# A change to a kernel

A Trainium2 kernel in Tile for eight cores. Each change is traced through the code before it is run; then its result is given, and at the end why.

## The inputs

From the reference program:

~~~python
kernel_name = 'mk_adj_resnorm_d4_adj_r2_7f3ae9'
~~~

The reference program's inputs, by name, type and shape, before any split over the cores:

~~~text
x: bfloat16 [8, 1500, 64]
adj: bfloat16 [8, 1500, 1500]
L0_gnn_kernel: bfloat16 [4, 64, 16]
L0_gnn_attention_kernel: bfloat16 [4, 64, 16]
L0_gnn_attention_kernel_2: bfloat16 [4, 64, 16]
L0_gnn_bias: bfloat16 [1, 1, 4, 16]
L2_gnn_weight: bfloat16 [64, 64]
L2_gnn_bias: bfloat16 [64]
~~~

## The kernel

This version passes the check below.

~~~python
import numpy as np
import concourse.bass as bass
import concourse.tile as tile
from concourse import mybir
from concourse.kernels.custom_comms.mesh import tile_mesh_allgather_device
F32 = mybir.dt.float32
BF16 = mybir.dt.bfloat16
F16 = mybir.dt.float16
ALU = mybir.AluOpType
ACT = mybir.ActivationFunctionType
AX = mybir.AxisListType
ET = mybir.EngineType
P = 125
T = 12
N = P * T
C = 3
TC = T // C
CW = P * TC
W = CW + 4
H = 4
D = 16
F = 64
BIG = 2048.0
EPS = 1e-5
GROUPS = [list(range(8))]
ACT_EVERY = 7
def input_shard_spec():
    m = ("core_a", "core_b", "hbm")
    return {"x": (m, None, None), "adj": (m, None, None)}
def kernel(tc, ins, outs):
    nc = tc.nc
    x_in, a_in, out = ins["x"], ins["adj"], outs[0]
    ident_np = np.zeros((P, 128), np.float32)
    ident_np[np.arange(P), np.arange(P)] = 1.0
    ident_d = nc.inline_tensor(ident_np, name="ident_c")
    with tc.sbuf_pool(name="const", bufs=1) as cp, tc.sbuf_pool(name="big", bufs=1) as bp:
        xb = cp.tile([P, T, F], BF16, name="xb")
        nc.sync.dma_start(out=xb[:].rearrange("p (c k) f -> p c k f", c=C), in_=x_in[0].rearrange("(c p k) f -> p c k f", c=C, k=TC))
        idf = cp.tile([P, 128], F32, name="idf")
        nc.gpsimd.dma_start(out=idf[:], in_=ident_d[:, :])
        kst = cp.tile([F, 3, H, D], BF16, name="kst")
        for i, nm in enumerate(("L0_gnn_attention_kernel", "L0_gnn_attention_kernel_2", "L0_gnn_kernel")):
            nc.scalar.dma_start(out=kst[:, i], in_=ins[nm].rearrange("h f d -> f h d"))
        an = []
        for t in range(T):
            a_t = bp.tile([P, N], BF16, name=f"an{t}")
            c, k = divmod(t, TC)
            nc.sync.dma_start(out=a_t[:], in_=a_in[0].rearrange("(c p k) j -> c k p j", c=C, k=TC)[c, k])
            an.append(a_t)
        bias0 = cp.tile([P, F], BF16, name="bias0")
        nc.sync.dma_start(out=bias0[:], in_=ins["L0_gnn_bias"].rearrange("a b h d -> (a b) (h d)").broadcast_to([P, F]))
        ww = cp.tile([128, F], BF16, name="ww")
        nc.sync.dma_start(out=ww[0:64], in_=ins["L2_gnn_weight"][:, :])
        nc.sync.dma_start(out=ww[64:128], in_=ins["L2_gnn_weight"][:, :])
        bias2 = cp.tile([P, F], BF16, name="bias2")
        nc.sync.dma_start(out=bias2[:], in_=ins["L2_gnn_bias"].rearrange("(a f) -> a f", a=1).broadcast_to([P, F]))
        kq = cp.tile([F, 2, H, 32], BF16, name="kq")
        nc.vector.memset(kq[:], 0.0)
        idb = cp.tile([P, 128], BF16, name="idb")
        nc.vector.tensor_copy(out=idb[:], in_=idf[:])
        id4 = cp.tile([P, 128], F16, name="id4")
        nc.vector.tensor_scalar(out=id4[:], in0=idf[:], scalar1=4.0, scalar2=None, op0=ALU.mult)
        nc.vector.tensor_copy(out=kq[:, :, :, 0:D], in_=kst[:, 0:2])
        epst = cp.tile([128, 1], F32, name="epst")
        nc.vector.memset(epst[:], EPS)
        mhalf = cp.tile([P, TC], F32, name="mhalf")
        nc.gpsimd.memset(mhalf[:], -0.5)
        fs = cp.tile([128, N + 4], F16, name="fs")
        fo = cp.tile([128, N + 4], F16, name="fo")
        ft = cp.tile([P, T, H, D + 1], F16, name="ft")
        xt = cp.tile([F, N], BF16, name="xt")
        nc.gpsimd.memset(fs[:, N:N + 4], 0.0)
        nc.gpsimd.memset(fo[:, N:N + 4], 0.0)
        nc.gpsimd.memset(ft[:, :, :, D:D + 1], 1.0)
        at, mt = [], []
        for c in range(C):
            a_c = bp.tile([P, T, W], BF16, name=f"at{c}")
            nc.gpsimd.memset(a_c[:, :, CW:W], 0.0)
            at.append(a_c)
            m_c = bp.tile([P, T, W], F16, name=f"mt{c}")
            nc.gpsimd.memset(m_c[:, :, CW:W], 0.0)
            mt.append(m_c)
        x0f = cp.tile([P, T, F], F32, name="x0f")
        x0h = cp.tile([P, T, F + 1], F16, name="x0h")
        nc.gpsimd.memset(x0h[:, :, F:F + 1], 1.0)
        dummy = cp.tile([P, 1], F32, name="dummy")
        def bc(ap, n):
            return ap.unsqueeze(2).to_broadcast([P, n, F])
        def layernorm(pool, y, n, o16, o32, tag, light=False):
            ve = nc.gpsimd if light else nc.vector
            s1 = pool.tile([P, n], F32, name="s1" + tag)
            nc.vector.reduce_sum(out=s1[:], in_=y, axis=AX.X)
            sq = pool.tile([P, n, F], F32, name="sq" + tag)
            if light:
                nc.gpsimd.tensor_tensor(out=sq[:], in0=y, in1=y, op=ALU.mult)
            else:
                nc.scalar.activation(out=sq[:], in_=y, func=ACT.Square)
            s2 = pool.tile([P, n], F32, name="s2" + tag)
            nc.vector.reduce_sum(out=s2[:], in_=sq[:], axis=AX.X)
            nm = pool.tile([P, n], F32, name="nm" + tag)
            ve.tensor_scalar(out=nm[:], in0=s1[:], scalar1=-1.0 / F, scalar2=0.0, op0=ALU.mult, op1=ALU.add)
            v = pool.tile([P, n], F32, name="v" + tag)
            ve.tensor_tensor(out=v[:], in0=s1[:], in1=nm[:], op=ALU.mult)
            ve.tensor_tensor(out=v[:], in0=v[:], in1=s2[:], op=ALU.add)
            rs = pool.tile([P, n], F32, name="rs" + tag)
            if light:
                nc.gpsimd.tensor_scalar(out=v[:], in0=v[:], scalar1=1.0 / F, scalar2=EPS, op0=ALU.mult, op1=ALU.add)
                nc.gpsimd.tensor_tensor(out=rs[:], in0=v[:], in1=mhalf[:, 0:n], op=ALU.pow)
            else:
                nc.scalar.activation(out=rs[:], in_=v[:], func=ACT.Sqrt, scale=1.0 / F, bias=epst[0:P])
                nc.vector.reciprocal(out=rs[:], in_=rs[:])
            yc = pool.tile([P, n, F], F32, name="yc" + tag)
            nc.gpsimd.tensor_tensor(out=yc[:], in0=y, in1=bc(nm[:], n), op=ALU.add)
            ve.tensor_tensor(out=o16, in0=yc[:], in1=bc(rs[:], n), op=ALU.mult)
            if o32 is not None:
                nc.gpsimd.tensor_tensor(out=o32, in0=yc[:], in1=bc(rs[:], n), op=ALU.mult)
        with tc.psum_pool(name="pm", bufs=1) as pm, tc.psum_pool(name="ps", bufs=6) as psp, \
                tc.sbuf_pool(name="wk", bufs=4) as wk, tc.sbuf_pool(name="we", bufs=8) as we, tc.sbuf_pool(name="lnp", bufs=2) as lnp:
            def flip(c, k, g, tp):
                t = c * TC + k
                for b in range(6):
                    cj, kj = divmod(6 * g + b, TC)
                    src = an[t][:].rearrange("i (c p k) -> i c k p", c=C, k=TC)[:, cj, kj, :]
                    nc.tensor.transpose(tp[:, b, 0:P], src, idb[:, 0:P])
            for g in range(3):
                tp = psp.tile([F, 4, 126], BF16, name="sc")
                for k in range(4):
                    nc.tensor.transpose(tp[:, k, 0:P], xb[:, 4 * g + k], idb[:, 0:P])
                nc.vector.tensor_copy(out=xt[:, g * CW:(g + 1) * CW].rearrange("f (k p) -> f k p", k=4), in_=tp[:, :, 0:P])
            for g in range(3):
                for i, dst in ((1, fo), (0, fs)):
                    pp = psp.tile([128, CW], F32, name="sc")
                    nc.tensor.matmul(pp[:], lhsT=kq[:, i].rearrange("f h d -> f (h d)"), rhs=xt[:, g * CW:(g + 1) * CW], start=True, stop=True)
                    nc.scalar.copy(out=dst[:, g * CW:(g + 1) * CW], in_=pp[:])
            for g in range(3):
                pp = psp.tile([P, 4, H, D], F32, name="sc")
                for k in range(4):
                    u = 4 * g + k
                    nc.tensor.matmul(pp[:, k].rearrange("p h d -> p (h d)"), lhsT=xt[:, u * P:(u + 1) * P], rhs=kst[:, 2].rearrange("f h d -> f (h d)"), start=True, stop=True)
                nc.vector.tensor_copy(out=ft[:, 4 * g:4 * g + 4, :, 0:D], in_=pp[:])
            for k in range(TC):
                for g in range(2):
                    tp = psp.tile([P, 6, 126], BF16, name="sc")
                    flip(0, k, g, tp)
                    us, ks = slice(6 * g, 6 * g + 6), slice(k * P, (k + 1) * P)
                    nc.scalar.copy(out=at[0][:, us, ks], in_=tp[:, :, 0:P])
                    nc.vector.tensor_scalar(out=mt[0][:, us, ks], in0=tp[:, :, 0:P], scalar1=BIG, scalar2=-BIG, op0=ALU.mult, op1=ALU.add)
            units = [(c, u, h) for c in range(C) for u in range(T) for h in range(H)]
            groups = [units[i:i + 3] for i in range(0, len(units), 3)]
            GPC = len(groups) // C
            sct, rt, et, accs = {}, {}, {}, {}
            def on_act(q):
                return q % ACT_EVERY == ACT_EVERY - 1
            def scores(gi):
                for un in groups[gi]:
                    c, u, h = un
                    sc = psp.tile([128, 512], F32, name="sc")
                    sct[un] = sc
                    nc.tensor.matmul(sc[:, 0:W], lhsT=fo[32 * h:32 * h + 32, u * P:u * P + 128], rhs=fs[32 * h:32 * h + 32, c * CW:c * CW + W], start=True, stop=False, skip_group_check=True)
            def lrelu(un, q):
                c, u, h = un
                sc = sct[un]
                if on_act(q):
                    r = wk.tile([P, W], F16, name="r")
                    nc.scalar.activation(out=r[:], in_=sc[0:P, 0:W], func=ACT.Relu)
                    rt[un] = r
                else:
                    r = wk.tile([P, W], F16, name="r")
                    nc.vector.scalar_tensor_tensor(out=r[:], in0=sc[0:P, 0:W], scalar=0.0, in1=mt[c][:, u, :], op0=ALU.max, op1=ALU.add)
                    rt[un] = r
            def expo(un, q):
                c, u, h = un
                sc = sct[un]
                nc.tensor.matmul(sc[:, 0:W], lhsT=id4[:], rhs=rt[un][:], start=False, stop=True, skip_group_check=True)
                e = we.tile([P, W], BF16, name="e")
                if on_act(q):
                    e0 = wk.tile([P, W], BF16, name="e0")
                    nc.scalar.activation(out=e0[:], in_=sc[0:P, 0:W], func=ACT.Exp, scale=0.05)
                    nc.gpsimd.tensor_tensor(out=e[:], in0=e0[:], in1=at[c][:, u, :], op=ALU.mult)
                else:
                    nc.scalar.activation(out=e[:], in_=sc[0:P, 0:W], func=ACT.Exp, scale=0.05)
                et[un] = e
            def attend(un):
                c, u, h = un
                if c not in accs:
                    accs[c] = pm.tile([128, TC, H, D + 1], F32, name="acc")
                for k in range(TC):
                    nc.tensor.matmul(accs[c][:, k, h, :], lhsT=et[un][:, k * P:k * P + 128], rhs=ft[:, u, h, :], start=(u == 0 and h == 0 and k == 0), stop=(u == T - 1), skip_group_check=True)
            misc = {}
            def flips(c, s):
                k, g, hf = s // 4, (s // 2) % 2, s % 2
                if hf == 0:
                    misc[0] = pm.tile([P, 6, 126], BF16, name="misc")
                tp = misc[0]
                t = c * TC + k
                for b in range(3 * hf, 3 * hf + 3):
                    cj, kj = divmod(6 * g + b, TC)
                    src = an[t][:].rearrange("i (c p k) -> i c k p", c=C, k=TC)[:, cj, kj, :]
                    nc.tensor.transpose(tp[:, b, 0:P], src, idb[:, 0:P])
                if hf == 1:
                    us, ks = slice(6 * g, 6 * g + 6), slice(k * P, (k + 1) * P)
                    nc.vector.tensor_copy(out=at[c][:, us, ks], in_=tp[:, :, 0:P])
                    nc.gpsimd.tensor_scalar(out=mt[c][:, us, ks], in0=at[c][:, us, ks], scalar1=BIG, scalar2=-BIG, op0=ALU.mult, op1=ALU.add)
            def finish(c):
                last = c == C - 1
                ve = nc.vector if last else nc.gpsimd
                a = lnp.tile([P, TC, H, D + 1], F32, name="a")
                nc.scalar.copy(out=a[:], in_=accs[c][0:P])
                if last:
                    nc.scalar.activation(out=dummy[:], in_=a[:, 0, 0, 0:1], func=ACT.Sqrt, scale=0.0, bias=epst[0:P])
                den = lnp.tile([P, TC, H], F32, name="den")
                dv = a[:, :, :, D:D + 1].rearrange("p k h o -> p k (h o)")
                ve.tensor_scalar(out=den[:], in0=dv, scalar1=0.0, scalar2=1.0, op0=ALU.is_equal, op1=ALU.mult)
                ve.tensor_tensor(out=den[:], in0=den[:], in1=dv, op=ALU.add)
                nc.vector.reciprocal(out=den[:], in_=den[:])
                y = lnp.tile([P, TC, H, D], F32, name="y0")
                ve.tensor_tensor(out=y[:], in0=a[:, :, :, 0:D], in1=den[:].unsqueeze(3).to_broadcast([P, TC, H, D]), op=ALU.mult)
                y3 = y[:].rearrange("p k h d -> p k (h d)")
                xs = slice(c * TC, (c + 1) * TC)
                ve.tensor_tensor(out=y3, in0=y3, in1=bias0[:].unsqueeze(1).to_broadcast([P, TC, F]), op=ALU.add)
                if last:
                    nc.vector.scalar_tensor_tensor(out=y3, in0=y3, scalar=0.0, in1=xb[:, xs, :], op0=ALU.max, op1=ALU.add)
                else:
                    nc.gpsimd.tensor_scalar(out=y3, in0=y3, scalar1=0.0, scalar2=1.0, op0=ALU.max, op1=ALU.mult)
                    nc.gpsimd.tensor_tensor(out=y3, in0=y3, in1=xb[:, xs, :], op=ALU.add)
                layernorm(lnp, y3, TC, x0h[:, xs, 0:F], x0f[:, xs, :], "a", light=not last)
            with tc.manual_schedule(engines={ET.PE}):
                scores(0)
                pend = []
                for gi, grp in enumerate(groups):
                    q0 = 3 * gi
                    c = grp[0][0]
                    lrelu(grp[0], q0)
                    if gi > 0:
                        expo(groups[gi - 1][2], q0 - 1)
                        attend(groups[gi - 1][0])
                    lrelu(grp[1], q0 + 1)
                    expo(grp[0], q0)
                    if gi > 0:
                        attend(groups[gi - 1][1])
                    if gi + 1 < len(groups):
                        scores(gi + 1)
                    lrelu(grp[2], q0 + 2)
                    expo(grp[1], q0 + 1)
                    if gi > 0:
                        attend(groups[gi - 1][2])
                        if gi % GPC == 0:
                            finish(c - 1)
                    if c + 1 < C:
                        flips(c + 1, gi % GPC)
                lastg = groups[-1]
                expo(lastg[2], 3 * len(groups) - 1)
                for un in lastg:
                    attend(un)
            finish(C - 1)
        with tc.psum_pool(name="pl", bufs=1) as pl, tc.sbuf_pool(name="l1", bufs=1) as lp:
            HT = T // 2
            def stat(t, u):
                k = t % TC
                return at[t // TC][:, u, k * P:k * P + 128]
            a1 = [pl.tile([128, HT, F + 1], F32, name=f"a1_{i}") for i in range(2)]
            for u in range(T):
                for t in range(T):
                    nc.tensor.matmul(a1[t // HT][:, t % HT, :], lhsT=stat(t, u), rhs=x0h[:, u, :], start=(u == 0 and t % HT == 0), stop=(u == T - 1), skip_group_check=True)
            x1f = lp.tile([P, T, F], F32, name="x1f")
            x1h = lp.tile([P, T, F], F16, name="x1h")
            xbb = lp.tile([P, T, F], F32, name="xbb")
            for i in range(2):
                sl = slice(i * HT, (i + 1) * HT)
                dn = lp.tile([P, HT], F32, name=f"dn{i}")
                dz = lp.tile([P, HT], F32, name=f"dz{i}")
                nc.vector.tensor_scalar(out=dn[:], in0=a1[i][0:P, :, F], scalar1=1.0, scalar2=None, op0=ALU.add)
                nc.vector.tensor_scalar(out=dz[:], in0=dn[:], scalar1=0.0, scalar2=1.2e-38, op0=ALU.is_equal, op1=ALU.mult)
                nc.vector.tensor_add(out=dn[:], in0=dn[:], in1=dz[:])
                nc.vector.reciprocal(out=dn[:], in_=dn[:])
                y = lp.tile([P, HT, F], F32, name=f"y1{i}")
                nc.vector.tensor_tensor(out=y[:], in0=a1[i][0:P, :, 0:F], in1=x0f[:, sl], op=ALU.add)
                nc.vector.tensor_tensor(out=y[:], in0=y[:], in1=bc(dn[:], HT), op=ALU.mult)
                nc.vector.tensor_tensor(out=y[:], in0=y[:], in1=x0f[:, sl], op=ALU.add)
                layernorm(lp, y[:], HT, x1h[:, sl], x1f[:, sl], f"b{i}")
                nc.gpsimd.tensor_tensor(out=xbb[:, sl], in0=x1f[:, sl], in1=bias2[:].unsqueeze(1).to_broadcast([P, HT, F]), op=ALU.add)
            agg = lp.tile([128, N + 4], F16, name="agg")
            nc.gpsimd.memset(agg[:, N:N + 4], 0.0)
            a2 = [pl.tile([128, CW], F32, name=f"a2_{c}") for c in range(C)]
            for u in range(T):
                q = 64 * (u % 2)
                for c in range(C):
                    nc.tensor.matmul(a2[c][q:q + 64, :], lhsT=x1h[:, u, :], rhs=at[c][:, u, 0:CW], start=(u < 2), stop=(u >= T - 2), skip_group_check=True)
            for c in range(C):
                if c == 1:
                    nc.vector.tensor_copy(out=agg[:, c * CW:(c + 1) * CW], in_=a2[c][:])
                else:
                    nc.scalar.copy(out=agg[:, c * CW:(c + 1) * CW], in_=a2[c][:])
            o2 = [pl.tile([128, HT, F], F32, name=f"a1_{i}") for i in range(2)]
            x2f = lp.tile([P, T, F], F32, name="x2f")
            x2h = lp.tile([P, T, F], F16, name="x2h")
            for t in range(T):
                nc.tensor.matmul(o2[t // HT][:, t % HT, :], lhsT=agg[:, t * P:t * P + 128], rhs=ww[:], start=True, stop=True, skip_group_check=True)
            for i in range(2):
                sl = slice(i * HT, (i + 1) * HT)
                y = lp.tile([P, HT, F], F32, name=f"y2{i}")
                nc.vector.tensor_tensor(out=y[:], in0=o2[i][0:P], in1=xbb[:, sl], op=ALU.add)
                layernorm(lp, y[:], HT, x2h[:, sl], x2f[:, sl], f"c{i}")
            a3 = [pl.tile([128, HT, F], F32, name=f"a3_{i}") for i in range(2)]
            for u in range(T):
                for t in range(T):
                    nc.tensor.matmul(a3[t // HT][:, t % HT, :], lhsT=stat(t, u), rhs=x2h[:, u, :], start=(u == 0 and t % HT == 0), stop=(u == T - 1), skip_group_check=True)
            mine = lp.tile([128, T, F], BF16, name="mine")
            nc.gpsimd.memset(mine[96:128], 0.0)
            for i in range(2):
                sl = slice(i * HT, (i + 1) * HT)
                y = lp.tile([P, HT, F], F32, name=f"y3{i}")
                nc.vector.scalar_tensor_tensor(out=y[:], in0=a3[i][0:P], scalar=0.5, in1=x2f[:, sl], op0=ALU.is_gt, op1=ALU.add)
                layernorm(lp, y[:], HT, mine[0:P, sl], None, f"d{i}")
            every = lp.tile([128, 8, T * F], BF16, name="every")
            tile_mesh_allgather_device(tc, every[:], mine[:].rearrange("p t f -> p (t f)"), "R p f -> S p R f", replica_groups=GROUPS)
            for b in range(8):
                eng = nc.sync if b % 2 == 0 else nc.scalar
                eng.dma_start(out=out[b].rearrange("(c p k) f -> p c (k f)", c=C, k=TC), in_=every[0:P, b, :].rearrange("p (c g) -> p c g", c=C))
~~~

## The check

Each version is built for the chip and then run in the instruction-level simulator with its race detector on. The run must end, and the outputs must be finite and agree with the reference within bounds. A version can fail by a data race, a semaphore race, a deadlock, NaN or inf, wrong values, a read of memory that it has not written, or a refusal by the build. The simulator fills memory that was never written with NaN and refuses most reads of bytes that still belong to an earlier tile. Tile gives a tile its slot at its first write; tiles of one tag take their slots in the order in which the code first writes them, while other ready work may be reordered; a deadlock over slots is found when the kernel is built.

## Change 1, to the kernel above

~~~diff
--- before.py
+++ after.py
@@ -10,13 +10,16 @@
 ACT = mybir.ActivationFunctionType
 AX = mybir.AxisListType
 ET = mybir.EngineType
-P = 125
+P = 128
 T = 12
-N = P * T
+N = 1500
+J0 = [min(P * t, N - P) for t in range(T)]
+DUP = P * T - N
 C = 3
 TC = T // C
-CW = P * TC
-W = CW + 4
+CO = [0, 512, 1024]
+CW = [512, 512, N - 1024]
+NP = 1536
 H = 4
 D = 16
 F = 64
@@ -24,29 +27,34 @@
 EPS = 1e-5
 GROUPS = [list(range(8))]
 ACT_EVERY = 7
+AHEAD = 4
+NX = 1488
 def input_shard_spec():
     m = ("core_a", "core_b", "hbm")
     return {"x": (m, None, None), "adj": (m, None, None)}
 def kernel(tc, ins, outs):
     nc = tc.nc
     x_in, a_in, out = ins["x"], ins["adj"], outs[0]
-    ident_np = np.zeros((P, 128), np.float32)
-    ident_np[np.arange(P), np.arange(P)] = 1.0
+    ident_np = np.eye(P, dtype=np.float32)
     ident_d = nc.inline_tensor(ident_np, name="ident_c")
     with tc.sbuf_pool(name="const", bufs=1) as cp, tc.sbuf_pool(name="big", bufs=1) as bp:
         xb = cp.tile([P, T, F], BF16, name="xb")
-        nc.sync.dma_start(out=xb[:].rearrange("p (c k) f -> p c k f", c=C), in_=x_in[0].rearrange("(c p k) f -> p c k f", c=C, k=TC))
-        idf = cp.tile([P, 128], F32, name="idf")
+        nc.scalar.dma_start(out=xb[:, 0:TC], in_=x_in[0][0:TC * P].rearrange("(t p) f -> p t f", p=P))
+        kst = cp.tile([F, 3, H, D], BF16, name="kst")
+        idf = cp.tile([P, P], F32, name="idf")
         nc.gpsimd.dma_start(out=idf[:], in_=ident_d[:, :])
-        kst = cp.tile([F, 3, H, D], BF16, name="kst")
         for i, nm in enumerate(("L0_gnn_attention_kernel", "L0_gnn_attention_kernel_2", "L0_gnn_kernel")):
             nc.scalar.dma_start(out=kst[:, i], in_=ins[nm].rearrange("h f d -> f h d"))
-        an = []
-        for t in range(T):
-            a_t = bp.tile([P, N], BF16, name=f"an{t}")
-            c, k = divmod(t, TC)
-            nc.sync.dma_start(out=a_t[:], in_=a_in[0].rearrange("(c p k) j -> c k p j", c=C, k=TC)[c, k])
-            an.append(a_t)
+        nc.scalar.dma_start(out=xb[:, TC:T - 1], in_=x_in[0][TC * P:(T - 1) * P].rearrange("(t p) f -> p t f", p=P))
+        nc.scalar.dma_start(out=xb[:, T - 1], in_=x_in[0][N - P:N])
+        at, mt = [], []
+        for u in range(T):
+            at.append(bp.tile([P, NP], BF16, name=f"at{u}"))
+            mt.append(bp.tile([P, N], F16, name=f"mt{u}"))
+            nc.sync.dma_start_transpose(out=at[u][:, 0:NX], in_=a_in[0][0:NX, J0[u]:J0[u] + P])
+        tl = cp.tile([P, T, 16], BF16, name="tl")
+        nc.sync.dma_start_transpose(out=tl[:, 0:T - 1, :], in_=a_in[0][N - 16:N, 0:(T - 1) * P])
+        nc.sync.dma_start_transpose(out=tl[:, T - 1, :], in_=a_in[0][N - 16:N, N - P:N])
         bias0 = cp.tile([P, F], BF16, name="bias0")
         nc.sync.dma_start(out=bias0[:], in_=ins["L0_gnn_bias"].rearrange("a b h d -> (a b) (h d)").broadcast_to([P, F]))
         ww = cp.tile([128, F], BF16, name="ww")
@@ -56,34 +64,26 @@
         nc.sync.dma_start(out=bias2[:], in_=ins["L2_gnn_bias"].rearrange("(a f) -> a f", a=1).broadcast_to([P, F]))
         kq = cp.tile([F, 2, H, 32], BF16, name="kq")
         nc.vector.memset(kq[:], 0.0)
-        idb = cp.tile([P, 128], BF16, name="idb")
+        fs = cp.tile([P, H, N], F16, name="fs")
+        fo = cp.tile([P, N], F16, name="fo")
+        ft = cp.tile([P, T, H, D + 1], F16, name="ft")
+        xt = cp.tile([F, N], BF16, name="xt")
+        nc.vector.memset(fs[:, :, 0:CW[0]], 0.0)
+        idb = cp.tile([P, P], BF16, name="idb")
         nc.vector.tensor_copy(out=idb[:], in_=idf[:])
-        id4 = cp.tile([P, 128], F16, name="id4")
+        id4 = cp.tile([P, P], F16, name="id4")
         nc.vector.tensor_scalar(out=id4[:], in0=idf[:], scalar1=4.0, scalar2=None, op0=ALU.mult)
         nc.vector.tensor_copy(out=kq[:, :, :, 0:D], in_=kst[:, 0:2])
-        epst = cp.tile([128, 1], F32, name="epst")
+        epst = cp.tile([P, 1], F32, name="epst")
         nc.vector.memset(epst[:], EPS)
         mhalf = cp.tile([P, TC], F32, name="mhalf")
         nc.gpsimd.memset(mhalf[:], -0.5)
-        fs = cp.tile([128, N + 4], F16, name="fs")
-        fo = cp.tile([128, N + 4], F16, name="fo")
-        ft = cp.tile([P, T, H, D + 1], F16, name="ft")
-        xt = cp.tile([F, N], BF16, name="xt")
-        nc.gpsimd.memset(fs[:, N:N + 4], 0.0)
-        nc.gpsimd.memset(fo[:, N:N + 4], 0.0)
         nc.gpsimd.memset(ft[:, :, :, D:D + 1], 1.0)
-        at, mt = [], []
-        for c in range(C):
-            a_c = bp.tile([P, T, W], BF16, name=f"at{c}")
-            nc.gpsimd.memset(a_c[:, :, CW:W], 0.0)
-            at.append(a_c)
-            m_c = bp.tile([P, T, W], F16, name=f"mt{c}")
-            nc.gpsimd.memset(m_c[:, :, CW:W], 0.0)
-            mt.append(m_c)
         x0f = cp.tile([P, T, F], F32, name="x0f")
         x0h = cp.tile([P, T, F + 1], F16, name="x0h")
-        nc.gpsimd.memset(x0h[:, :, F:F + 1], 1.0)
         dummy = cp.tile([P, 1], F32, name="dummy")
+        def undup(tile_ap):
+            nc.gpsimd.memset(tile_ap[0:DUP], 0.0)
         def bc(ap, n):
             return ap.unsqueeze(2).to_broadcast([P, n, F])
         def layernorm(pool, y, n, o16, o32, tag, light=False):
@@ -114,93 +114,82 @@
             ve.tensor_tensor(out=o16, in0=yc[:], in1=bc(rs[:], n), op=ALU.mult)
             if o32 is not None:
                 nc.gpsimd.tensor_tensor(out=o32, in0=yc[:], in1=bc(rs[:], n), op=ALU.mult)
-        with tc.psum_pool(name="pm", bufs=1) as pm, tc.psum_pool(name="ps", bufs=6) as psp, \
-                tc.sbuf_pool(name="wk", bufs=4) as wk, tc.sbuf_pool(name="we", bufs=8) as we, tc.sbuf_pool(name="lnp", bufs=2) as lnp:
-            def flip(c, k, g, tp):
-                t = c * TC + k
-                for b in range(6):
-                    cj, kj = divmod(6 * g + b, TC)
-                    src = an[t][:].rearrange("i (c p k) -> i c k p", c=C, k=TC)[:, cj, kj, :]
-                    nc.tensor.transpose(tp[:, b, 0:P], src, idb[:, 0:P])
-            for g in range(3):
-                tp = psp.tile([F, 4, 126], BF16, name="sc")
-                for k in range(4):
-                    nc.tensor.transpose(tp[:, k, 0:P], xb[:, 4 * g + k], idb[:, 0:P])
-                nc.vector.tensor_copy(out=xt[:, g * CW:(g + 1) * CW].rearrange("f (k p) -> f k p", k=4), in_=tp[:, :, 0:P])
-            for g in range(3):
-                for i, dst in ((1, fo), (0, fs)):
-                    pp = psp.tile([128, CW], F32, name="sc")
-                    nc.tensor.matmul(pp[:], lhsT=kq[:, i].rearrange("f h d -> f (h d)"), rhs=xt[:, g * CW:(g + 1) * CW], start=True, stop=True)
-                    nc.scalar.copy(out=dst[:, g * CW:(g + 1) * CW], in_=pp[:])
-            for g in range(3):
-                pp = psp.tile([P, 4, H, D], F32, name="sc")
-                for k in range(4):
-                    u = 4 * g + k
-                    nc.tensor.matmul(pp[:, k].rearrange("p h d -> p (h d)"), lhsT=xt[:, u * P:(u + 1) * P], rhs=kst[:, 2].rearrange("f h d -> f (h d)"), start=True, stop=True)
-                nc.vector.tensor_copy(out=ft[:, 4 * g:4 * g + 4, :, 0:D], in_=pp[:])
-            for k in range(TC):
-                for g in range(2):
-                    tp = psp.tile([P, 6, 126], BF16, name="sc")
-                    flip(0, k, g, tp)
-                    us, ks = slice(6 * g, 6 * g + 6), slice(k * P, (k + 1) * P)
-                    nc.scalar.copy(out=at[0][:, us, ks], in_=tp[:, :, 0:P])
-                    nc.vector.tensor_scalar(out=mt[0][:, us, ks], in0=tp[:, :, 0:P], scalar1=BIG, scalar2=-BIG, op0=ALU.mult, op1=ALU.add)
+        with tc.psum_pool(name="pm", bufs=1) as pm, tc.psum_pool(name="ps", bufs=7) as psp, \
+                tc.sbuf_pool(name="wk", bufs=5) as wk, tc.sbuf_pool(name="we", bufs=10) as we, tc.sbuf_pool(name="lnp", bufs=2) as lnp:
+            def xpose(c):
+                tp = psp.tile([F, TC, P], BF16, name="sc")
+                for k in range(TC):
+                    nc.tensor.transpose(tp[:, k, :], xb[:, TC * c + k], idb[:])
+                w = CW[c] // P * P
+                nc.vector.tensor_copy(out=xt[:, CO[c]:CO[c] + w], in_=tp[:].rearrange("f k p -> f (k p)")[:, 0:w])
+                if w < CW[c]:
+                    nc.vector.tensor_copy(out=xt[:, CO[c] + w:CO[c] + CW[c]], in_=tp[:, TC - 1, P - (CW[c] - w):P])
+            def project(c, i):
+                pp = psp.tile([P, 512], F32, name="sc")
+                cs = slice(CO[c], CO[c] + CW[c])
+                nc.tensor.matmul(pp[:, 0:CW[c]], lhsT=kq[:, i].rearrange("f h d -> f (h d)"), rhs=xt[:, cs], start=True, stop=True)
+                if i == 1:
+                    nc.scalar.copy(out=fo[:, cs], in_=pp[:, 0:CW[c]])
+                else:
+                    for h in range(H):
+                        hs = slice(32 * h, 32 * h + 32)
+                        if h % 2 == 0:
+                            nc.vector.tensor_copy(out=fs[hs, h, cs], in_=pp[hs, 0:CW[c]])
+                        else:
+                            nc.scalar.copy(out=fs[hs, h, cs], in_=pp[hs, 0:CW[c]])
+            def feats(c):
+                pp = psp.tile([P, TC, H, D], F32, name="sc")
+                for k in range(TC):
+                    u = TC * c + k
+                    nc.tensor.matmul(pp[:, k].rearrange("p h d -> p (h d)"), lhsT=xt[:, J0[u]:J0[u] + P], rhs=kst[:, 2].rearrange("f h d -> f (h d)"), start=True, stop=True)
+                nc.vector.tensor_copy(out=ft[:, TC * c:TC * c + TC, :, 0:D], in_=pp[:])
+                if c == C - 1:
+                    undup(ft[:, T - 1])
+            def masks(c, u):
+                cs = slice(CO[c], CO[c] + CW[c])
+                if c == C - 1:
+                    nc.gpsimd.tensor_copy(out=at[u][:, NX:N], in_=tl[:, u, 16 - (N - NX):16])
+                nc.gpsimd.tensor_scalar(out=mt[u][:, cs], in0=at[u][:, cs], scalar1=BIG, scalar2=-BIG, op0=ALU.mult, op1=ALU.add)
             units = [(c, u, h) for c in range(C) for u in range(T) for h in range(H)]
-            groups = [units[i:i + 3] for i in range(0, len(units), 3)]
-            GPC = len(groups) // C
+            NU = len(units)
+            UPC = NU // C
             sct, rt, et, accs = {}, {}, {}, {}
             def on_act(q):
                 return q % ACT_EVERY == ACT_EVERY - 1
-            def scores(gi):
-                for un in groups[gi]:
-                    c, u, h = un
-                    sc = psp.tile([128, 512], F32, name="sc")
-                    sct[un] = sc
-                    nc.tensor.matmul(sc[:, 0:W], lhsT=fo[32 * h:32 * h + 32, u * P:u * P + 128], rhs=fs[32 * h:32 * h + 32, c * CW:c * CW + W], start=True, stop=False, skip_group_check=True)
-            def lrelu(un, q):
-                c, u, h = un
-                sc = sct[un]
+            def score(q):
+                c, u, h = units[q]
+                sc = psp.tile([P, 512], F32, name="sc")
+                sct[q] = sc
+                nc.tensor.matmul(sc[:, 0:CW[c]], lhsT=fo[:, J0[u]:J0[u] + P], rhs=fs[:, h, CO[c]:CO[c] + CW[c]], start=True, stop=False, skip_group_check=True)
+            def lrelu(q):
+                c, u, h = units[q]
+                r = wk.tile([P, 512], F16, name="r")
+                rt[q] = r
                 if on_act(q):
-                    r = wk.tile([P, W], F16, name="r")
-                    nc.scalar.activation(out=r[:], in_=sc[0:P, 0:W], func=ACT.Relu)
-                    rt[un] = r
-                else:
-                    r = wk.tile([P, W], F16, name="r")
-                    nc.vector.scalar_tensor_tensor(out=r[:], in0=sc[0:P, 0:W], scalar=0.0, in1=mt[c][:, u, :], op0=ALU.max, op1=ALU.add)
-                    rt[un] = r
-            def expo(un, q):
-                c, u, h = un
-                sc = sct[un]
-                nc.tensor.matmul(sc[:, 0:W], lhsT=id4[:], rhs=rt[un][:], start=False, stop=True, skip_group_check=True)
-                e = we.tile([P, W], BF16, name="e")
+                    nc.scalar.activation(out=r[:, 0:CW[c]], in_=sct[q][:, 0:CW[c]], func=ACT.Relu)
+                else:
+                    nc.vector.scalar_tensor_tensor(out=r[:, 0:CW[c]], in0=sct[q][:, 0:CW[c]], scalar=0.0, in1=mt[u][:, CO[c]:CO[c] + CW[c]], op0=ALU.max, op1=ALU.add)
+            def expo(q):
+                c, u, h = units[q]
+                sc = sct[q]
+                w = CW[c]
+                nc.tensor.matmul(sc[:, 0:w], lhsT=id4[:], rhs=rt[q][:, 0:w], start=False, stop=True, skip_group_check=True)
+                e = we.tile([P, 512], BF16, name="e")
                 if on_act(q):
-                    e0 = wk.tile([P, W], BF16, name="e0")
-                    nc.scalar.activation(out=e0[:], in_=sc[0:P, 0:W], func=ACT.Exp, scale=0.05)
-                    nc.gpsimd.tensor_tensor(out=e[:], in0=e0[:], in1=at[c][:, u, :], op=ALU.mult)
-                else:
-                    nc.scalar.activation(out=e[:], in_=sc[0:P, 0:W], func=ACT.Exp, scale=0.05)
-                et[un] = e
-            def attend(un):
-                c, u, h = un
-                if c not in accs:
-                    accs[c] = pm.tile([128, TC, H, D + 1], F32, name="acc")
+                    e0 = wk.tile([P, 512], BF16, name="e0")
+                    nc.scalar.activation(out=e0[:, 0:w], in_=sc[:, 0:w], func=ACT.Exp, scale=0.05)
+                    nc.gpsimd.tensor_tensor(out=e[:, 0:w], in0=e0[:, 0:w], in1=at[u][:, CO[c]:CO[c] + w], op=ALU.mult)
+                else:
+                    nc.scalar.activation(out=e[:, 0:w], in_=sc[:, 0:w], func=ACT.Exp, scale=0.05)
+                et[q] = e
+            def attend(q):
+                c, u, h = units[q]
+                first = c not in accs
+                if first:
+                    accs[c] = pm.tile([P, TC, H, D + 1], F32, name="acc")
                 for k in range(TC):
-                    nc.tensor.matmul(accs[c][:, k, h, :], lhsT=et[un][:, k * P:k * P + 128], rhs=ft[:, u, h, :], start=(u == 0 and h == 0 and k == 0), stop=(u == T - 1), skip_group_check=True)
-            misc = {}
-            def flips(c, s):
-                k, g, hf = s // 4, (s // 2) % 2, s % 2
-                if hf == 0:
-                    misc[0] = pm.tile([P, 6, 126], BF16, name="misc")
-                tp = misc[0]
-                t = c * TC + k
-                for b in range(3 * hf, 3 * hf + 3):
-                    cj, kj = divmod(6 * g + b, TC)
-                    src = an[t][:].rearrange("i (c p k) -> i c k p", c=C, k=TC)[:, cj, kj, :]
-                    nc.tensor.transpose(tp[:, b, 0:P], src, idb[:, 0:P])
-                if hf == 1:
-                    us, ks = slice(6 * g, 6 * g + 6), slice(k * P, (k + 1) * P)
-                    nc.vector.tensor_copy(out=at[c][:, us, ks], in_=tp[:, :, 0:P])
-                    nc.gpsimd.tensor_scalar(out=mt[c][:, us, ks], in0=at[c][:, us, ks], scalar1=BIG, scalar2=-BIG, op0=ALU.mult, op1=ALU.add)
+                    o = J0[TC * c + k] - CO[c]
+                    nc.tensor.matmul(accs[c][:, k, h, :], lhsT=et[q][:, o:o + P], rhs=ft[:, u, h, :], start=(first and k == 0), stop=(u == T - 1), skip_group_check=True)
             def finish(c):
                 last = c == C - 1
                 ve = nc.vector if last else nc.gpsimd
@@ -224,40 +213,66 @@
                     nc.gpsimd.tensor_scalar(out=y3, in0=y3, scalar1=0.0, scalar2=1.0, op0=ALU.max, op1=ALU.mult)
                     nc.gpsimd.tensor_tensor(out=y3, in0=y3, in1=xb[:, xs, :], op=ALU.add)
                 layernorm(lnp, y3, TC, x0h[:, xs, 0:F], x0f[:, xs, :], "a", light=not last)
+                nc.gpsimd.memset(x0h[:, xs, F:F + 1], 1.0)
+                if last:
+                    undup(x0h[:, T - 1])
+            todo = {}
+            def at_step(q, f, *a):
+                todo.setdefault(q, []).append((f, a))
+            xpose(0)
+            project(0, 1)
+            project(0, 0)
+            for u in range(4):
+                masks(0, u)
+            at_step(0, feats, 0)
+            at_step(2, xpose, 1)
+            at_step(4, project, 1, 1)
+            at_step(6, feats, 1)
+            at_step(9, xpose, 2)
+            at_step(12, project, 2, 1)
+            at_step(15, feats, 2)
+            at_step(8, lambda: nc.gpsimd.memset(fs[:, :, CO[1]:N], 0.0))
+            at_step(24, project, 1, 0)
+            at_step(60, project, 2, 0)
+            for c in range(C):
+                for u in range(T):
+                    if c or u >= 4:
+                        at_step(UPC * c + 4 * u - 13, masks, c, u)
+            attq, done = [], set()
             with tc.manual_schedule(engines={ET.PE}):
-                scores(0)
-                pend = []
-                for gi, grp in enumerate(groups):
-                    q0 = 3 * gi
-                    c = grp[0][0]
-                    lrelu(grp[0], q0)
-                    if gi > 0:
-                        expo(groups[gi - 1][2], q0 - 1)
-                        attend(groups[gi - 1][0])
-                    lrelu(grp[1], q0 + 1)
-                    expo(grp[0], q0)
-                    if gi > 0:
-                        attend(groups[gi - 1][1])
-                    if gi + 1 < len(groups):
-                        scores(gi + 1)
-                    lrelu(grp[2], q0 + 2)
-                    expo(grp[1], q0 + 1)
-                    if gi > 0:
-                        attend(groups[gi - 1][2])
-                        if gi % GPC == 0:
-                            finish(c - 1)
-                    if c + 1 < C:
-                        flips(c + 1, gi % GPC)
-                lastg = groups[-1]
-                expo(lastg[2], 3 * len(groups) - 1)
-                for un in lastg:
-                    attend(un)
+                for q in range(AHEAD):
+                    score(q)
+                for q in range(NU + 8):
+                    for f, a in todo.get(q, ()):
+                        f(*a)
+                    if q < NU:
+                        if q + AHEAD < NU:
+                            score(q + AHEAD)
+                        if q + 2 < NU and on_act(q + 2):
+                            lrelu(q + 2)
+                        if not on_act(q):
+                            lrelu(q)
+                        expo(q)
+                        attq.append((q + (5 if on_act(q) else 2), q))
+                    for d, qq in sorted(attq):
+                        c = units[qq][0]
+                        if d <= q and not any(units[z][0] < c for _, z in attq):
+                            attend(qq)
+                            attq.remove((d, qq))
+                            if not any(units[z][0] == c for _, z in attq) and q >= UPC * (c + 1) + 1 and c not in done:
+                                done.add(c)
+                                if c < C - 1:
+                                    finish(c)
             finish(C - 1)
         with tc.psum_pool(name="pl", bufs=1) as pl, tc.sbuf_pool(name="l1", bufs=1) as lp:
             HT = T // 2
             def stat(t, u):
-                k = t % TC
-                return at[t // TC][:, u, k * P:k * P + 128]
+                return at[u][:, J0[t]:J0[t] + P]
+            def stat_fin(t, u):
+                c, k = divmod(t, TC)
+                return at[u][:, CO[c]:CO[c] + 4 * P].rearrange("j (p k) -> j k p", k=TC)[:, k, :]
+            for u in range(T):
+                nc.gpsimd.memset(at[u][:, N:NP], 0.0)
             a1 = [pl.tile([128, HT, F + 1], F32, name=f"a1_{i}") for i in range(2)]
             for u in range(T):
                 for t in range(T):
@@ -278,42 +293,51 @@
                 nc.vector.tensor_tensor(out=y[:], in0=y[:], in1=bc(dn[:], HT), op=ALU.mult)
                 nc.vector.tensor_tensor(out=y[:], in0=y[:], in1=x0f[:, sl], op=ALU.add)
                 layernorm(lp, y[:], HT, x1h[:, sl], x1f[:, sl], f"b{i}")
+                if i == 1:
+                    undup(x1h[:, T - 1])
                 nc.gpsimd.tensor_tensor(out=xbb[:, sl], in0=x1f[:, sl], in1=bias2[:].unsqueeze(1).to_broadcast([P, HT, F]), op=ALU.add)
-            agg = lp.tile([128, N + 4], F16, name="agg")
-            nc.gpsimd.memset(agg[:, N:N + 4], 0.0)
-            a2 = [pl.tile([128, CW], F32, name=f"a2_{c}") for c in range(C)]
+            agg = lp.tile([128, N], F16, name="agg")
+            a2 = [pl.tile([128, 512], F32, name=f"a2_{c}") for c in range(C)]
             for u in range(T):
                 q = 64 * (u % 2)
                 for c in range(C):
-                    nc.tensor.matmul(a2[c][q:q + 64, :], lhsT=x1h[:, u, :], rhs=at[c][:, u, 0:CW], start=(u < 2), stop=(u >= T - 2), skip_group_check=True)
+                    nc.tensor.matmul(a2[c][q:q + 64, 0:CW[c]], lhsT=x1h[:, u, :], rhs=at[u][:, CO[c]:CO[c] + CW[c]], start=(u < 2), stop=(u >= T - 2), skip_group_check=True)
             for c in range(C):
                 if c == 1:
-                    nc.vector.tensor_copy(out=agg[:, c * CW:(c + 1) * CW], in_=a2[c][:])
-                else:
-                    nc.scalar.copy(out=agg[:, c * CW:(c + 1) * CW], in_=a2[c][:])
+                    nc.vector.tensor_copy(out=agg[:, CO[c]:CO[c] + CW[c]], in_=a2[c][:, 0:CW[c]])
+                else:
+                    nc.scalar.copy(out=agg[:, CO[c]:CO[c] + CW[c]], in_=a2[c][:, 0:CW[c]])
             o2 = [pl.tile([128, HT, F], F32, name=f"a1_{i}") for i in range(2)]
-            x2f = lp.tile([P, T, F], F32, name="x2f")
+            x2s = lp.tile([P, T, F], F16, name="x2s")
+            nc.gpsimd.memset(x2s[96:128, 2 * TC:], 0.0)
             x2h = lp.tile([P, T, F], F16, name="x2h")
             for t in range(T):
-                nc.tensor.matmul(o2[t // HT][:, t % HT, :], lhsT=agg[:, t * P:t * P + 128], rhs=ww[:], start=True, stop=True, skip_group_check=True)
+                nc.tensor.matmul(o2[t // HT][:, t % HT, :], lhsT=agg[:, J0[t]:J0[t] + P], rhs=ww[:], start=True, stop=True, skip_group_check=True)
             for i in range(2):
                 sl = slice(i * HT, (i + 1) * HT)
                 y = lp.tile([P, HT, F], F32, name=f"y2{i}")
                 nc.vector.tensor_tensor(out=y[:], in0=o2[i][0:P], in1=xbb[:, sl], op=ALU.add)
-                layernorm(lp, y[:], HT, x2h[:, sl], x2f[:, sl], f"c{i}")
+                layernorm(lp, y[:], HT, x2h[:, sl], None, f"c{i}")
+                for t in range(i * HT, (i + 1) * HT):
+                    c, k = divmod(t, TC)
+                    lo = DUP if t == T - 1 else 0
+                    eng = nc.sync if t % 2 == 0 else nc.scalar
+                    eng.dma_start(out=x2s[32 * k:32 * k + (P - lo) // 4, TC * c:TC * c + TC, :], in_=x2h[lo:P, t, :])
+                if i == 1:
+                    undup(x2h[:, T - 1])
             a3 = [pl.tile([128, HT, F], F32, name=f"a3_{i}") for i in range(2)]
             for u in range(T):
                 for t in range(T):
-                    nc.tensor.matmul(a3[t // HT][:, t % HT, :], lhsT=stat(t, u), rhs=x2h[:, u, :], start=(u == 0 and t % HT == 0), stop=(u == T - 1), skip_group_check=True)
+                    nc.tensor.matmul(a3[t // HT][:, t % HT, :], lhsT=stat_fin(t, u), rhs=x2h[:, u, :], start=(u == 0 and t % HT == 0), stop=(u == T - 1), skip_group_check=True)
             mine = lp.tile([128, T, F], BF16, name="mine")
-            nc.gpsimd.memset(mine[96:128], 0.0)
             for i in range(2):
                 sl = slice(i * HT, (i + 1) * HT)
                 y = lp.tile([P, HT, F], F32, name=f"y3{i}")
-                nc.vector.scalar_tensor_tensor(out=y[:], in0=a3[i][0:P], scalar=0.5, in1=x2f[:, sl], op0=ALU.is_gt, op1=ALU.add)
+                nc.vector.scalar_tensor_tensor(out=y[:], in0=a3[i][0:P], scalar=0.5, in1=x2s[:, sl], op0=ALU.is_gt, op1=ALU.add)
                 layernorm(lp, y[:], HT, mine[0:P, sl], None, f"d{i}")
             every = lp.tile([128, 8, T * F], BF16, name="every")
             tile_mesh_allgather_device(tc, every[:], mine[:].rearrange("p t f -> p (t f)"), "R p f -> S p R f", replica_groups=GROUPS)
             for b in range(8):
                 eng = nc.sync if b % 2 == 0 else nc.scalar
-                eng.dma_start(out=out[b].rearrange("(c p k) f -> p c (k f)", c=C, k=TC), in_=every[0:P, b, :].rearrange("p (c g) -> p c g", c=C))
+                eng.dma_start(out=out[b][0:1024].rearrange("(c p k) f -> p c (k f)", c=2, k=TC), in_=every[:, b, 0:2 * TC * F].rearrange("p (c g) -> p c g", c=2))
+                eng.dma_start(out=out[b][1024:N].rearrange("(p k) f -> p (k f)", k=TC), in_=every[0:(N - 1024) // TC, b, 2 * TC * F:])
~~~

### Trace

1. The diff, in its order.
 - Constants: `P = 128`, `N = 1500`, overlapping last tile `J0[11] = 1372`, `DUP = 36`, column chunks `CO`/`CW = [512, 512, 476]`, `NP = 1536`, `NX = 1488`.
 - Loads: `xb` in three DMAs on the scalar queue; `an` gone; `at[u]` filled by `dma_start_transpose`; tail through `tl`.
 - Constants: `fs` becomes `[P, H, N]`, zeroed around head blocks; `undup` added; the ones in `x0h` move to `finish`.
 - Attention: `sc` 7 slots, `misc` gone, `r`/`e0` 5, `e` 10; helpers `xpose`, `project`, `feats`, `masks`; per-unit loop with `todo` and `attq`.
 - Later layers: `stat`, `stat_fin`, `agg` without padding, `x2s` by DMA in place of `x2f`, no `mine` memset, output stores split in two.

2. Node tiling. `J0` = 0, 128, …, 1280, 1372. Tile 11 holds nodes 1372..1499, whose first 36 repeat tile 10's 1372..1407. `xb[:, T - 1]` loads `x_in[0][N - P:N]`, consistent. Any contraction over nodes must drop one copy. `undup(ft[:, T - 1])` zeroes ft including its ones column; `x0h`, `x1h` and `x2h` are each undup'd before their matmuls and after their layernorm. All four contractions are covered, and each memset starts at partition 0.

3. Transposed loads. `at[u][:, 0:NX]` takes `a_in[0][0:1488, J0[u]:J0[u]+128]`, so partition is j and column is i. The old code loaded `a_in` to BF16 on sync, and the Trainium skill says HWDGE cannot cast, so the source is 2-byte. 1488 = 93·16, destination is SBUF, and `at` rows of 3072 bytes and `tl[:, 11, :]` at byte 352 keep 32-byte alignment. Are two transpose streams in flight? The skill's DMA page warns of corruption between streams; all fourteen are issued by `nc.sync`, one stream.
 The tail: `[16, 1408]` goes to `tl[:, 0:11, :]`, with 128 partitions, 11 blocks and 16 rows, the natural split of 1408. Whether the builder accepts that three-dimensional output is not printed. `masks` copies `tl[:, u, 4:16]`, rows 1488..1499, to columns 1488..1499. Right, if accepted.

4. `xt`. For c = 2, `w = 384`; columns 1024..1407 come from blocks 0..2. The rest, 1408..1499, comes from `tp[:, 3, 36:128]`, nodes 1372+36 onward. Correct. The BF16 transposes have even counts, unit step and 4-byte starts.

5. Scores. `kq` leaves rows 16..31 of each head zero, so `fo` is finite on 128 partitions. `fs[hs, h, cs]` holds only head h at 32h..32h+31, with zeros elsewhere from the memsets, so contraction over 128 rows yields one head. Who zeroes chunks 1 and 2 first? `at_step(8, lambda ...)` precedes `project(1, 0)` at 24 and `project(2, 0)` at 60. First use: chunk 1 scores are traced at q = 44, chunk 2 at 92. For `fo`: u = 4 is scored at q = 12 after step 4; u = 8 at q = 28 after step 12. `feats(1)` at 6 and `feats(2)` at 15 follow `xpose` at 2 and 9, and precede attends of u = 4 and u = 8.

6. Masks. Units (0, 4, ·) begin at 16, masks at step 3; (1, 0) at 48, masks at 35; (2, 11) at 140, masks at 127. Units on the act path multiply `at[u]` columns, including the tail; for c = 2 the tail copy is in the same `masks` call, earlier in trace order. No read precedes its writer.

7. PSUM and slots. `acc` is 4·4·17·4 = 1088 bytes, one bank; `sc` takes seven; eight in all. Can PE wait forever? At step q before `expo(q)`, the scores whose release needs later PE work are q..q+4, five, and one helper tile at a time is drained by Vector or Scalar. Seven slots suffice. For r, `lrelu(q + 2)` is written early only on act units, so at most three are live of 5. For e, act units wait 5 steps, about six live of 10.

8. Boundary of chunks by hand. Act units are 6, 13, …, 41, 48, 55. At q = 49, unit 47 is due and attended; nothing of chunk 0 remains and 49 ≥ 49, so `finish(0)` is emitted. At q = 51 unit 49 (c = 1, h = 1) is the first attended, before 48, due 53. Would `start` go wrong? `first = c not in accs` makes unit 49, k = 0 carry it; the bank's bits clear, and other regions (unit 48, h = 0 too) overwrite at first write, as the skill's PSUM page states. At q = 97 unit 95 ends chunk 1 and `finish(1)` follows; chunk 2 starts with 96 at 98. Unit 139 is due 144, 143 due 145; the loop runs to 151. Every unit is attended. The new `acc` waits only for the Scalar copy in `finish`, which needs earlier PE work.
 Columns: for c = 2, k = 3, `o = 348`, ending at 476, exactly the written width of `e`.

9. Layer 1 and 2. `stat` reads at most column 1499. `a1` is 6·65·4 = 1560 bytes, within a bank. `pl` has two a1, three a2 and two a3 banks, seven. `a2[c][q:q+64, 0:CW[c]]` starts at u = 0 and u = 1 on separate quadrants. `agg` covers 1500 columns, and the last lhsT ends at 1500.

10. `x2s`. Final node order is 512c + 4p' + k'. Source tile t = 4c+k, row p gives p' = 32k + p//4, k' = p%4: destination `x2s[32k:32k+32, 4c:4c+4, :]`, flat order equal. For t = 11, rows 36..127 are 92 nodes, 23 partitions 96..118, correct. Partitions 119..127 of blocks 8..11 stay zero from the memset, which starts at 96 and is traced before the DMAs. `undup(x2h[:, T - 1])` follows that read in trace and writes rows 0..35 only, which that read does not touch, so the two need no order. Open question: `[32, 4, 64]` against `[128, 64]` are equal in elements, not in shape; a builder demanding equal shapes would refuse. Each side steps partitions only in dim 0, so the hardware rule is kept. The builder's check is not printed.

11. `stat_fin` for c = 2 reads columns 1024..1535; 1500..1535 are zeroed by `memset(at[u][:, N:NP], 0.0)`, traced before. Rows beyond 118 give zero; layernorm with `EPS` stays finite, so all of `mine` is written. Using fp16 `x2s` rather than fp32 costs about 5e-4 relative, below the bf16 output's rounding; the `is_gt` threshold still sees fp32 `a3`.

12. Output. Nodes 0..1023 as p = 128, c = 2; 1024..1499 as p = 119, k = 4 from columns 512..767. Matches step 10. SBUF falls: `an` (36000 bytes per partition) is gone, and `fs` grows by about 9000, so no sum is needed.

13. Weighing. Ordering, indices, slots, duplicates and never-written bytes close. What remains is builder acceptance of the `tl` transpose output and the unequal-shape `x2s` DMA, neither contradicted by a stated rule. The riskiest new access is the zero-padded `stat_fin` read, closed by the `at[u][:, N:NP]` memset. Forecast: it passes, with a refusal by the build as the main alternative.

Verdict before the run: it passes the check (chance of passing: 75 in 100).

### Result

The version passed the check.

## Why change 1 passed

A near version read memory that it had not written, or went out of bounds:

~~~text
concourse.bass_interp.WorkerFailure: Worker process crashed during simulation: 1 (exit code 1), 2 (exit code 1), 3 (exit code 1), 4 (exit code 1), 5 (exit code 1), 6 (exit code 1), 7 (exit code 1), 8 (exit code 1)
Worker 1 raised RuntimeError: Attempt to read data for sbuf tensor mt3_120 (id: 16) accessed memory that's uninitialized
(The other workers' errors are in this exception's `raised`, and on stderr.)
~~~

From that version to this one:

~~~diff
--- before.py
+++ after.py
@@ -185,9 +185,10 @@
             def attend(q):
                 c, u, h = units[q]
-                if c not in accs:
+                first = c not in accs
+                if first:
                     accs[c] = pm.tile([P, TC, H, D + 1], F32, name="acc")
                 for k in range(TC):
                     o = J0[TC * c + k] - CO[c]
-                    nc.tensor.matmul(accs[c][:, k, h, :], lhsT=et[q][:, o:o + P], rhs=ft[:, u, h, :], start=(u == 0 and h == 0 and k == 0), stop=(u == T - 1), skip_group_check=True)
+                    nc.tensor.matmul(accs[c][:, k, h, :], lhsT=et[q][:, o:o + P], rhs=ft[:, u, h, :], start=(first and k == 0), stop=(u == T - 1), skip_group_check=True)
             def finish(c):
                 last = c == C - 1
@@ -222,5 +223,5 @@
             project(0, 1)
             project(0, 0)
-            for u in range(3):
+            for u in range(4):
                 masks(0, u)
             at_step(0, feats, 0)
@@ -231,9 +232,10 @@
             at_step(12, project, 2, 1)
             at_step(15, feats, 2)
+            at_step(8, lambda: nc.gpsimd.memset(fs[:, :, CO[1]:N], 0.0))
             at_step(24, project, 1, 0)
             at_step(60, project, 2, 0)
             for c in range(C):
                 for u in range(T):
-                    if c or u >= 3:
+                    if c or u >= 4:
                         at_step(UPC * c + 4 * u - 13, masks, c, u)
             attq, done = [], set()
@@ -254,8 +256,8 @@
                         attq.append((q + (5 if on_act(q) else 2), q))
                     for d, qq in sorted(attq):
-                        if d <= q:
+                        c = units[qq][0]
+                        if d <= q and not any(units[z][0] < c for _, z in attq):
                             attend(qq)
                             attq.remove((d, qq))
-                            c = units[qq][0]
                             if not any(units[z][0] == c for _, z in attq) and q >= UPC * (c + 1) + 1 and c not in done:
                                 done.add(c)
~~~

The easiest place to break was the timetable of `masks`, since a helper filed under a step that never comes does not run. The loop visits `for q in range(NU + 8)`, so q starts at 0. The formula `UPC * c + 4 * u - 13` gives -1 for c = 0, u = 3, and 3 for u = 4.

In the near version `range(3)` wrote u = 0..2 and `u >= 3` filed u = 3 under -1. Columns 0..511 of `mt3` were then never written. Its first reader is likely `lrelu(12)`, which takes `in1=mt[u]`. The message names `mt3_120` as uninitialized. Here `range(4)` covers u = 3 directly and the first step filed for `masks` is 3. The code's loop bounds decide the case; the check supplies the rule on unwritten reads.

Two other changes guard later faults; their effect alone was not run. The last difference, the test `not any(units[z][0] < c for _, z in attq)`, holds back no unit on this timetable, since each chunk's last attend falls before the next chunk's first due step. The `fs[:, :, CO[1]:N]` memset at step 8 zeroes what chunk 1 scores first read at q = 44. `first` puts `start` on unit 49, attended at q = 51, before unit 48 at q = 53. With `start` on unit 48, the has_written bits set by units 49 and 50 would be cleared and their sums overwritten, by the Trainium skill's PSUM page.

On a chip. No chip run of this version is shown, and a pass in the simulator leaves that open.

The trace in hindsight. Step 6 decided it, with steps 5 and 8, though step 6 sampled u = 4, (1, 0) and (2, 11) and never tried u = 3, the edge where the formula turns negative; `range(4)` closes it.

Step 7 is off: "about six live of 10". Recounted, at most four `e` tiles are live: the act unit and the last three units. The conclusion stands.

Step 13 ranks the `stat_fin` read riskiest; the mask timetable was the narrower margin. The pass settles the doubts of steps 3 and 10, which rested on unprinted builder checks: the build accepts the `tl` transpose output and the unequal-shape `x2s` copy.

To carry over. When work is filed under computed loop steps, evaluate the formula at the first item not handled beforehand and confirm that the step is one the loop visits. When attends are reordered, check which matmul issued first carries `start`.
